# A change to a kernel

A Trainium2 kernel in raw Bass. Each change is traced through the code before it is run; then its result is given, and at the end why.

## The inputs

From the reference program:

~~~python
kernel_name = 'mk_conv_preact_d2_conv_nchw512_6231d8'
~~~

The reference program's inputs, by name, type and shape:

~~~text
x: float32 [16, 512, 32, 32]
L0_conv_q_w: float32 [512, 512]
L0_conv_kv_w: float32 [1024, 512]
L0_conv_dw_w: float32 [512, 1, 3, 3]
L0_conv_dw_b: float32 [512]
L0_conv_bn_gamma: float32 [512]
L0_conv_bn_beta: float32 [512]
L0_conv_bn_mean: float32 [512]
L0_conv_bn_var: float32 [512]
L0_conv_pw_w: float32 [512, 512, 1, 1]
L0_conv_pw_b: float32 [512]
L0_conv_proj_w: float32 [512, 512]
L0_conv_proj_b: float32 [512]
L0_conv_enh1_w: float32 [512, 512]
L0_conv_enh1_b: float32 [512]
L0_conv_enh2_w: float32 [512, 512]
L0_conv_enh2_b: float32 [512]
L1_conv_bias: float32 [512]
L1_conv_up_filter: float32 [12]
L1_conv_down_filter: float32 [12]
~~~

## The kernel

This version passes the check below. Parts that the changes do not touch are left out, as marked.

~~~python
from contextlib import ExitStack
import concourse.bass as bass
from concourse import mybir
F32 = mybir.dt.float32
F32R = mybir.dt.float32r
I32 = mybir.dt.int32
U32 = mybir.dt.uint32
ALU = mybir.AluOpType
ACT = mybir.ActivationFunctionType
AX = mybir.AxisListType
P = 128
B, C, H, W = 16, 512, 32, 32
N = H * W
CT = C // P
NT = N // P
HALF = 512
HEADS, POOL = 8, 7
AG = POOL * POOL
PAIR = 2 * AG
AGS = HEADS * AG
HD = C // HEADS
SCALE = float(HD) ** -0.5
GROUP = C // 32
GN_EPS, BN_EPS = 1e-5, 1e-5
SLOPE, CLAMP, ROOT2 = 0.2, 256.0, 2.0 ** 0.5
# ... lines 26 to 28 left out
MR, MC = 4, 8
PHASES = (2 * H + TAPS - 2) // 2
WH, WW = MR + 5, MC + 5
WIN_N = WH * WW
PT_N = 4 * MR * MC
ROWS, COLS = range(0, PHASES, MR), range(0, PHASES, MC)
PADH = 5 + ROWS[-1] + MR
SPANS = [(max(0, n - 5), max(0, 5 - n), min(W, n + MC) - max(0, n - 5)) for n in COLS]
PATCHES = [(m, n) for m in ROWS for n in COLS]
# ... lines 38 to 45 stand in the diff
NORM_PARTS = 6
COLS_AT = {ROWS_AT + POOL: (0, 1, 2), ROWS_AT + POOL + 1: (3, 4), ROWS_AT + POOL + 2: (5, 6)}
POOL_XT = (3, 5, 7)
# ... lines 49 to 54 left out
Z_AT = {ITEMS * pair + SECTION_PATCHES[z][-1] // 2 + 2: (pair, z) for pair in range(2) for z in range(3)}
Z_LAST = (1, 2)
def z_bank(pair, z, c):
    return 2 * ((3 * pair + z) % 2) + c
def down_part(p):
# ... lines 60 to 62 left out
    return (z, slice(k_lo - first, k_hi - first), slice(l_lo, l_hi),
            slice(k_lo - k0, k_hi - k0), slice(l_lo - l0, l_hi - l0))
def build(nc, x, wq, wk, wvT, pwT, projT, proj, w1T, w2T, dw_w, dw_b, bn_g, bn_b, bn_m, bn_v, pw_b,
          proj_b, enh1_b, enh2_b, bias, up_f, down_f, out, agent_dram, filt_dram):
    with ExitStack() as ctx:
        def sb(name, shape, dt=F32):
            return ctx.enter_context(nc.sbuf_tensor(name, shape, dt))
        def overlay(name, shape):
            with nc.sbuf_tensor(name, shape, F32) as full:
                pass
            return full, sb(name + "_r", shape, F32R)
        def sem(name):
            return ctx.enter_context(nc.semaphore(name))
        w_q, w_k, w_vT, w_projT, w_p1 = [sb(n, [P, CT, C]) for n in ("w_q", "w_k", "w_vT", "w_projT", "w_p1")]
# ... lines 77 to 83 stand in the diff
        par = sb("par", [P, 8, CT])
        tapb = sb("tapb", [P, CT])
        b1p = sb("b1p", [P, CT])
        area = sb("area", [P, POOL, POOL])
        xin = sb("xin", [P, CT, N])
        xn, xn_r = overlay("xn", [P, CT, N])
        x2, x2_r = overlay("x2", [P, CT, N])
        reg_m, reg_m_r = overlay("reg_m", [P, HEADS // 2, C])
# ... lines 92 to 97 left out
        mix_out = prep[0:AG, MIX:MIX + C]
        mix_in = prep[:, MIX + C:MIX + C + CT * AG].rearrange("p (t i j) -> p t i j", i=POOL, j=POOL)
        pwo = prep[:, AGS + 3 * CT * AG:AGS + 4 * CT * AG].rearrange("p (t a) -> p t a", a=AG)
        xwin, reg_f = overlay("xwin", [P, RING, C])
        f_hi = reg_f[0:PAIR]
        reg_a, reg_a_r = overlay("reg_a", [P, NT * C + NT * AGS + 3 * CT * AGS])
        def part(start, *shape, of=reg_a):
            n = 1
            for k in shape:
                n *= k
            names = "abcd"[:len(shape)]
            return of[:, start:start + n].rearrange(f"p ({' '.join(names)}) -> p {' '.join(names)}",
                                                       **dict(zip(names, shape)))
        xT, pT = part(0, NT, C), part(NT * C, NT, AGS)
        pxT = part(NT * (C + AGS), CT, AGS)
        g_k_hi, g_q_hi = [part(NT * (C + AGS) + k * CT * AGS, CT, AGS, of=reg_a_r) for k in (1, 2)]
        g_k_lo = reg_m_r[:].rearrange("p t c -> p (t c)")[:, AGS:AGS + CT * AGS].rearrange("p (t a) -> p t a", t=CT)
        x_ring = [reg_f[:, 0:2], reg_f[:, 2:4], part(NT * (C + AGS), 2, C, of=reg_a_r)]
        BAND_N = PADH * WW
        XPAD = CT * len(COLS) * BAND_N
        xpad_run = part(0, CT, len(COLS), BAND_N)
        xpad = part(0, CT, len(COLS), BAND_N).rearrange("p t n (h w) -> p t n h w", w=WW)
        LOW = 2 * len(COLS) * BAND_N
        f_lo = part(LOW, CT, C, of=reg_a_r)[0:PAIR]
        m_lo = part(LOW + CT * C, CT, C, of=reg_a_r)[0:PAIR]
# ... lines 123 to 128 stand in the diff
        qT_hi = reg_y_r[:, CT * N:2 * CT * N].rearrange("p (n t s) -> p n t s", n=NT, t=4)
        qT_lo = x2_r[:].rearrange("p c (h t s) -> p (c h) t s", h=2, t=4)
        kmax_run, ksum_run = reg_y[:, 0:AGS], reg_y[:, AGS:2 * AGS]
        qp = reg_y[:, 2 * AGS:6 * AGS].rearrange("p (s a) -> p s a", s=4)
        g_q_lo = reg_y_r[:, 6 * AGS:(6 + CT) * AGS].rearrange("p (t a) -> p t a", t=CT)
        YPT = RING * HALF
        rowsum = reg_y[:, YPT:YPT + CT * POOL * W].rearrange("p (t i w) -> p t i w", t=CT, i=POOL)
        CPAD = YPT + CT * POOL * W
# ... lines 137 to 142 stand in the diff
        at_in = reg_y[0:PAIR, ATI:ATI + CT * P].rearrange("p (t d) -> p t d", t=HEADS // 2)
        kmax = sb("kmax", [PAIR, HEADS // 2])
        ones = sb("ones", [P, 1])
        krec = sb("krec", [PAIR, HEADS // 2])
        qmax, qsum = sb("qmax", [P, 2, HEADS]), sb("qsum", [P, 2, HEADS])
        bns = sb("bns", [P, CT, 2, 6])
        stat = sb("stat", [P, CT, 2])
        gs = sb("gs", [P, CT, 2])
        small = sb("small", [P, 8, CT])
        nv, ny, nt1, nt2 = [small[:, k, :] for k in range(4)]
        rstd, shift = [small[:, 4 + k, :] for k in range(2)], [small[:, 6 + k, :] for k in range(2)]
        idle = [sb(f"idle{j}", [P, 8]) for j in range(2)]
        carried = [0, 0]
        fzero = x2[0:2, 1, HALF:HALF + FILT]
        frow = [x2[0:WIN_N, 2, 2 * MR * j:2 * MR * j + 2 * MR] for j in range(2)]
        fcol = [x2[0:WIN_N, 3, 2 * MC * j:2 * MC * j + 2 * MC] for j in range(2)]
        psum = ctx.enter_context(nc.psum_tensor("psum", [P, 8, HALF], F32))
# ... lines 160 to 166 left out
        v_op, v_tap, v_p1, v_b1, v_dn, v_bias = [sem(n) for n in ("v_op", "v_tap", "v_p1", "v_b1", "v_dn", "v_bias")]
# ... lines 168 to 176 left out
            sem("pn_ready"), sem("mix_made"), sem("mix_ready"), sem("mix_stored"), sem("mix_loaded"))
        pw_ready, pwo_ready = sem("pw_ready"), sem("pwo_ready")
        at_stored, at_loaded, at_turned, at_ready = sem("at_stored"), sem("at_loaded"), sem("at_turned"), sem("at_ready")
# ... lines 180 to 185 stand in the diff
        sk_made, sT_ready, kmax_run_ready = sem("sk_made"), sem("sT_ready"), sem("kmax_run_ready")
        kmax_turned, kmax_ready, kmax_spread = sem("kmax_turned"), sem("kmax_ready"), sem("kmax_spread")
# ... lines 188 to 200 left out
        win_made, win_ready = sem("win_made"), sem("win_ready")
        up_made, relu_ready, up_read = sem("up_made"), sem("relu_ready"), sem("up_read")
# ... lines 203 to 210 left out
        def row(v):
            return v.rearrange("(a n) -> a n", a=1)
        def token_tile(nt):
            start = 2 * P * (nt // 2) + nt % 2
            return slice(start, start + 2 * P - 1, 2)
# ... lines 216 to 224 stand in the diff
            return reg_y_r[:, 6 * AGS + HALF * k:6 * AGS + HALF * k + HALF]
        def pT_ring(n, k):
            if n % 4 < 2:
                return part(NT * (C + AGS) + AGS * (2 * (n % 4) + k), AGS, of=reg_a_r)
            return g_k_lo[:, 2 * (n % 4 - 2) + k, :]
        def xT_low_part(eng, n):
            return eng.tensor_tensor(xT_ring(n, 1), xT[:, n, :], xT_ring(n, 0).bitcast(F32), ALU.subtract)
# ... lines 232 to 234 left out
        def _(sp):
            def load_x(i, first=False):
                for t in range(CT):
                    sp.dma_start(xin[:, t, :], x[i].rearrange("(t p) n -> t p n", p=P)[t])\
                        .then_inc(x_first[t] if first else x_loaded, 16)
            def load_pw():
                sp.dma_start(w_pwT, tiles(pwT)).then_inc(pw_load, 16)
            def mix_bounce(i):
                sp.wait_ge(mix_ready, i + 1)
                sp.dma_start(agent_dram[1].rearrange("(a c) -> a c", a=AG), mix_out).then_inc(mix_stored, 16)
                sp.wait_ge(mix_stored, 16 * i + 16)
                sp.dma_start(mix_in.rearrange("p t i j -> p t (i j)"),
                             agent_dram[1].rearrange("(t p a) -> p t a", t=CT, p=P)).then_inc(mix_loaded, 16)
            def agent_bounce(i, first=False):
                sp.wait_ge(pwo_ready, i + 1)
                sp.dma_start(agent_dram[0].rearrange("(t p a) -> p t a", t=CT, p=P), pwo).then_inc(at_stored, 16)
                sp.wait_ge(at_stored, 16 * i + 16)
                if not first:
                    sp.wait_ge(at_turned, i)
                for hh in range(2):
                    src = agent_dram[0].rearrange("(t h i d) -> h i t d", t=HEADS // 2, h=2, i=AG)[hh]
                    sp.dma_start(at_in[AG * hh:AG * hh + AG, :, HD * hh:HD * hh + HD], src).then_inc(at_loaded, 16)
            def store(b, pair, half):
                sp.wait_ge(z_ready, 12 * b + 6 * pair + (4 if half == 0 else 6))
                for c in range(2):
                    t = 2 * pair + c
                    sp.dma_start(out[b].rearrange("(t p) n -> t p n", p=P)[t, :, HALF * half:HALF * half + HALF],
                                 x2[:, t, HALF * half:HALF * half + HALF]).then_inc(x2_moved, 16)
            load_x(0, first=True)
            sp.wait_ge(pool_setup, 1)
            sp.dma_start(m_bias[0:AG, :], row(proj_b).broadcast_to([AG, C])).then_inc(row_load, 16)
            sp.dma_start(x2[0:AG, 0, 0:C], row(enh2_b).broadcast_to([AG, C])).then_inc(x2_moved, 16)
            sp.dma_start(filt_dram, fzero).then_inc(f_store, 16)
            sp.wait_ge(f_store, 16)
            for j, f in enumerate((up_f, down_f)):
                sp.dma_start(filt_dram[j:j + 1, 16:16 + TAPS], row(f)).then_inc(f_store, 16)
            sp.wait_ge(f_store, 48)
            for j in range(2):
                for dst, start, steps in ((frow[j], 10, [[2, WH], [0, WW], [1, 2 * MR]]),
                                          (fcol[j], 2, [[0, WH], [2, WW], [1, 2 * MC]])):
                    sp.dma_start(dst,
                                 bass.AP(tensor=filt_dram.tensor, offset=FILT * j + start, ap=steps)).then_inc(f_load, 16)
            mix_bounce(0)
# ... lines 278 to 291 stand in the diff
                    mix_bounce(b + 1)
                store(b, 1, 0)
# ... lines 294 to 296 left out
            with sp.Fori(0, B - 1, 1) as b:
                image(b, True)
            image(B - 1, False)
            sp.wait_ge(x2_moved, 16 + 16 * 8 * B)
        @block.gpsimd
        def _(pool):
            links = [0]
            def link(ins, base, carried=True):
                links[0] += 1
                ins.then_inc(pchain, 1)
                pool.wait_ge(pchain, base + links[0])
                if not carried:
                    carry(pool, 0)
            pool.memset(ident[:], 0.0)
# ... lines 311 to 316 stand in the diff
            for i, (r0, r1) in enumerate(WIN):
                for par_j in range(2):
# ... lines 319 to 321 left out
            link(pool.affine_select(out=ident[:], in_=ident[:], compare_op=ALU.not_equal, fill=1.0, base=0,
                                    pattern=[[-1, P]], channel_multiplier=1), 0)
# ... lines 324 to 342 stand in the diff
                    ins = pool.tensor_scalar(pooled[:, t], pooled[:, t], rstd[0][:, t:t + 1],
                                             shift[0][:, t:t + 1], ALU.mult, ALU.add)
                ins.then_inc(pn_ready, 1)
                pool.wait_ge(mix_loaded, 16 * i + 16)
                carry(pool, 0)
                link(pool.memset(cpad, 0.0), base, carried=False)
                for t in range(CT):
                    ins = pool.tensor_copy(cpad[:, t, 1:1 + POOL, 1:1 + POOL], mix_in[:, t])
                link(ins, base)
                pool.wait_ge(v_tap, 1)
                for k in range(9):
                    win = cpad[:, :, k // 3:k // 3 + POOL, k % 3:k % 3 + POOL]
                    tap = tapw[:, :, k:k + 1].rearrange("p t (a b) -> p t a b", a=1).broadcast_to([P, CT, POOL, POOL])
                    if k == 0:
                        link(pool.tensor_tensor(conv, win, tap, ALU.mult), base)
                    else:
                        link(pool.tensor_tensor(ctmp, win, tap, ALU.mult), base)
                        link(pool.tensor_tensor(conv, conv, ctmp, ALU.add), base)
                c3 = conv.rearrange("p t i j -> p t (i j)")
                tb = tapb[:].rearrange("p (t o) -> p t o", o=1).broadcast_to([P, CT, AG])
                link(pool.tensor_tensor(c3, c3, tb, ALU.add), base, carried=False)
                pool.tensor_scalar(c3, c3, 0.0, None, ALU.max).then_inc(conv_ready, 1)
            agent_conv(0, 0)
            assert links[0] == PCHAIN_BEFORE, ("PCHAIN_BEFORE", links[0])
            def image(b, ahead):
                links[0] = 0
                base = PCHAIN_BEFORE + PCHAIN_IMAGE * b
                for n in range(NT):
                    pool.wait_ge(qrec_ready, NT * b + n + 1)
                    e = qp[:, n % 4, :].rearrange("p (h a) -> p h a", h=HEADS)
                    r = qsum[:, n % 2, :].rearrange("p (h o) -> p h o", o=1).broadcast_to([P, HEADS, AG])
                    pool.tensor_tensor(e, e, r, ALU.mult).then_inc(qp_ready, 1)
# ... lines 375 to 390 left out
                carry(pool, 0)
                border(0)
                border(1)
                for i in range(8):
                    nh, f = i // 4, i % 4
                    cs = slice(HALF * nh, HALF * nh + HALF)
                    pool.wait_ge(h1_full, 8 * b + i + 1)
# ... lines 398 to 408 stand in the diff
                image(b, True)
            image(B - 1, False)
        @block.scalar
        def _(act):
            def copy(out_, in_, scale=1.0):
                return act.activation(out_, in_, ACT.Copy, scale=scale)
            def norm_x(i, t):
                act.wait_ge(norm_ready, i + 1)
                act.activation(xn[:, t, :], xin[:, t, :], ACT.Identity, scale=rstd[0][:, t:t + 1],
                               bias=shift[0][:, t:t + 1]).then_inc(xn_ready, 1)
            def turn_agents(i):
                act.wait_ge(at_turned, i + 1)
                copy(at_bd, psum[:, 1, 0:AGS].rearrange("p (t a) -> p t a", a=PAIR), SCALE).then_inc(at_ready, 1)
            def g_copy(i, g):
                act.wait_ge(g_made, 8 * i + g + 1)
                copy((g_k_hi if g < CT else g_q_hi)[:, g % CT, :], psum[:, 4 + g % 4, 0:AGS]).then_inc(g_high, 1)
            def x_split(i, n):
# ... lines 426 to 429 left out
                copy(ring(n, 0), xn[:, :, token_tile(n)]).then_inc(x_high, 1)
# ... lines 431 to 433 left out
            for dst, src, loaded in ((pw_in, proj, p1_load), (p1_in, w1T, p1_load), (w_pwT, pwT, pw_load), (w_k[:], wk, kq_load),
                                     (w_q[:], wq, kq_load), (w_vT[:], wvT, v_load), (w_projT[:], projT, proj_load),
                                     (w2_in, w2T, w2_load)):
                act.dma_start(dst, tiles(src)).then_inc(loaded, 16)
# ... lines 438 to 444 left out
            def image(b, ahead):
                def xT_copy(n):
                    act.wait_ge(xT_made, NT * b + n + 1)
                    copy(xT[:, n, :], psum[:, 4, :]).then_inc(xT_ready[0], 1)
                def sT_copy(n):
                    act.wait_ge(sk_made, NT * b + n + 1)
                    copy(pT[:, n, :], psum[:, n % 2, 0:AGS]).then_inc(sT_ready, 1)
# ... lines 452 to 457 left out
                def xT_split(n):
# ... lines 459 to 463 left out
                    copy(xT_ring(n, 0), xT[:, n, :]).then_inc(xT_high, 1)
                def p_split(n):
                    act.wait_ge(kexp_ready, NT * b + n + 1)
                    copy(pT_ring(n, 0), pT[:, n, :]).then_inc(p_high, 1)
                def px_copy(t):
                    act.wait_ge(px_made, 4 * b + t + 1)
                    copy(pxT[:, t, :], psum[:, PX_BANKS[t], 0:AGS]).then_inc(px_ready, 1)
                def qT_copy(n):
                    act.wait_ge(qT_made, NT * b + n + 1)
                    copy(qT_hi[0:PAIR, n], psum[0:PAIR, 6, :].rearrange("p (t n) -> p t n", t=4))\
# ... lines 474 to 500 left out
                for t in range(4):
                    act.wait_ge(f_made, 4 * b + t + 1)
                    copy(f_hi[:, t, :], psum[0:PAIR, 4 + t, :], krec[:, t:t + 1]).then_inc(f_ready, 1)
                for t in range(1, 4):
                    act.wait_ge(m_made, 4 * b + t + 1)
                    copy(m_hi[:, t, :], psum[0:PAIR, t, :], krec[:, t:t + 1]).then_inc(m_high, 1)
                for i in range(8):
                    nh, f = i // 4, i % 4
                    act.wait_ge(h1_made, 8 * b + i + 1)
                    act.activation(h1_hi[:, f, HALF * nh:HALF * nh + HALF], psum[:, (4 + i) % 8, :], ACT.Relu,
                                   bias=b1p[:, f:f + 1]).then_inc(h1_ready, 1)
                def pad(t, n):
                    c0, at, cn = SPANS[n]
                    act.activation(xpad[:, t, n, 5:5 + H, at:at + cn],
                                   x2[:, t, :].rearrange("p (h w) -> p h w", h=H)[:, :, c0:c0 + cn],
                                   ACT.Identity, scale=rstd[1][:, t:t + 1], bias=shift[1][:, t:t + 1])\
                        .then_inc(xpad_ready[0], 1)
                act.wait_ge(norm1_ready, 2 * b + 1)
                for n in range(len(COLS)):
# ... lines 520 to 526 stand in the diff
                        .then_inc(relu_ready, 1)
                win_copy(0)
                win_copy(1)
                relu(0)
                for s in range(STEPS):
                    if s + 2 < STEPS:
                        win_copy(s + 2)
                    if s + 1 < STEPS:
# ... lines 535 to 554 left out
        def _(dve):
            links = [0]
            def link(ins, base, carried=True):
                links[0] += 1
                ins.then_inc(chain, 1)
                dve.wait_ge(chain, base + links[0])
                if not carried:
                    carry(dve, 1)
            def rsqrt(v, y, base, part=None):
                a, c = nt1[:, 0:v.shape[1]], nt2[:, 0:v.shape[1]]
                if part in (None, 0):
                    link(dve.tensor_scalar(a.bitcast(U32), v.bitcast(U32), 1, None, ALU.logical_shift_right), base)
                    link(dve.tensor_scalar(y.bitcast(I32), a.bitcast(I32), -1.0, float(0x5F3759DF), ALU.mult, ALU.add), base)
                    link(dve.tensor_scalar(v, v, -0.5, None, ALU.mult), base)
                for step in range(1, 4):
                    if part in (None, step):
                        link(dve.tensor_tensor(a, y, v, ALU.mult), base)
                        link(dve.tensor_tensor(c, a, y, ALU.mult), base)
                        link(dve.scalar_tensor_tensor(y, c, 1.5, y, ALU.add, ALU.mult), base)
            def bn_stats(src, t, half):
                return dve.bn_stats(bns[:, t, half, :], src[:, t, HALF * half:HALF * half + HALF])
            def channel_stats(tiles_, base, ready):
                for t in tiles_:
                    ins = dve.bn_aggr(stat[:, t, :], bns[:, t])
                ts = slice(tiles_[0], tiles_[-1] + 1)
                link(ins, base)
                link(dve.tensor_tensor(nt1[:, 0:len(tiles_)], stat[:, ts, 0], stat[:, ts, 0], ALU.mult), base)
                dve.tensor_tensor(stat[:, ts, 1], stat[:, ts, 1], nt1[:, 0:len(tiles_)], ALU.add).then_inc(ready, 1)
            def group_norm(made, i, bank, which, tiles_, base, ready, part=None):
                n = len(tiles_)
                ts = slice(tiles_[0], tiles_[-1] + 1)
                if part in (None, 0):
                    dve.wait_ge(made, i + 1)
                    dve.tensor_copy(gs[:, ts, :].rearrange("p t s -> p (t s)"), psum[:, bank, 0:2 * n])\
# ... lines 589 to 592 left out
                if part is None:
                    rsqrt(nv[:, 0:n], rstd[which][:, ts], base)
                elif 1 <= part <= 4:
                    rsqrt(nv[:, 0:n], rstd[which][:, ts], base, part - 1)
                if part in (None, NORM_PARTS - 1):
                    dve.scalar_tensor_tensor(shift[which][:, ts], gs[:, ts, 0], -1.0, rstd[which][:, ts], ALU.mult, ALU.mult)\
                        .then_inc(ready, 1)
            def pool_rows(i_img, i):
                r0, r1 = WIN[i]
                src = xin[:].rearrange("p t (h w) -> p t w h", h=H)[:, :, :, r0:r1]
                return dve.tensor_reduce(rowsum[:, :, i, :], src, AX.X, ALU.add)
# ... lines 604 to 607 left out
            def mix_copy(i, bank):
                dve.wait_ge(mix_made, i + 1)
                dve.tensor_copy(mix_out, psum[0:AG, bank, :]).then_inc(mix_ready, 1)
            def pwo_copy(i, bank, first=False):
# ... lines 612 to 614 left out
                dve.tensor_tensor(pwo, psum[:, bank, 0:CT * AG].rearrange("p (t a) -> p t a", t=CT),
                                  par[:, 5, :].rearrange("p (t o) -> p t o", o=1).broadcast_to([P, CT, AG]), ALU.add)\
                    .then_inc(pwo_ready, 1)
            def x_rest(i, n):
                dve.wait_ge(x_high, NT * i + n + 1)
                dve.tensor_tensor(ring(n, 1), xn[:, :, token_tile(n)], ring(n, 0).bitcast(F32), ALU.subtract)\
                    .then_inc(x_low, 1)
            def g_rest(i, g):
                dve.wait_ge(g_high, 8 * i + g + 1)
                hi, lo = (g_k_hi, g_k_lo) if g < CT else (g_q_hi, g_q_lo)
                dve.tensor_tensor(lo[:, g % CT, :], psum[:, 4 + g % 4, 0:AGS], hi[:, g % CT, :].bitcast(F32), ALU.subtract)\
# ... lines 626 to 643 left out
            link(dve.tensor_tensor(ny, ny, par[:, 1, :], ALU.mult), 0)
            link(dve.tensor_tensor(nt1, par[:, 0, :], par[:, 3, :], ALU.subtract), 0)
            link(dve.tensor_tensor(nt1, nt1, ny, ALU.mult), 0)
            link(dve.tensor_tensor(tapb[:], nt1, par[:, 2, :], ALU.add), 0)
            dve.tensor_tensor(tapw[:], tapw[:], ny.rearrange("p (t o) -> p t o", o=1).broadcast_to([P, CT, 9]),
                              ALU.mult).then_inc(v_tap, 1)
            mix_copy(0, 7)
            for t in range(CT):
                dve.wait_ge(pe_p1, t + 1)
                dve.tensor_copy(w_p1[:, t, :], psum[:, t, :]).then_inc(v_p1, 1)
# ... lines 654 to 665 stand in the diff
            pwo_copy(0, 5, first=True)
            dve.wait_ge(pe_dn, 1)
            dve.tensor_copy(op_dn[:].rearrange("p a b -> p (a b)"), psum[:, 6, 0:WIN_N]).then_inc(v_dn, 1)
            dve.wait_ge(w2_load, 16)
            link(dve.tensor_copy(flat(w_2T_hl[:, 0]), flat(w2_in)), 0)
            dve.tensor_tensor(flat(w_2T_hl[:, 1]), flat(w2_in), flat(w_2T_hl[:, 0]).bitcast(F32), ALU.subtract).then_inc(w_split, 1)
# ... lines 672 to 675 left out
            assert links[0] == CHAIN_BEFORE, ("CHAIN_BEFORE", links[0])
            def image(b, ahead):
                links[0] = 0
                base = CHAIN_BEFORE + CHAIN_IMAGE * b
# ... lines 680 to 690 left out
                def k_sub(n):
                    if n == 0:
                        dve.wait_ge(kmax_spread, b + 1)
                    dve.tensor_tensor(pT[:, n, :], pT[:, n, :], psum[:, 1, 0:AGS], ALU.subtract).then_inc(ksub_ready, 1)
# ... lines 695 to 697 left out
                def q_sub(n):
# ... lines 699 to 701 left out
                    dve.tensor_tensor(qp[:, n % 4, :].rearrange("p (h a) -> p h a", h=HEADS), s,
                                      qmax[:, n % 2, :].rearrange("p (h o) -> p h o", o=1).broadcast_to([P, HEADS, AG]),
                                      ALU.subtract).then_inc(qsub_ready, 1)
# ... lines 705 to 711 left out
                def qT_rest(n):
                    hi, src = qT_hi[0:PAIR, n], psum[0:PAIR, 6 + n % 2, :].rearrange("p (t n) -> p t n", t=4)
                    if n % 2:
                        dve.wait_ge(qT_made, NT * b + n + 1)
                        dve.tensor_copy(hi, src).then_inc(qT_ready[1], 1)
                    dve.wait_ge(qT_ready[n % 2], 4 * b + n // 2 + 1)
                    dve.tensor_tensor(qT_lo[0:PAIR, n], src, hi.bitcast(F32), ALU.subtract).then_inc(qT_low, 1)
# ... lines 719 to 765 left out
                for hh in range(2):
                    r, c = slice(HD * hh, HD * hh + HD), slice(AG * hh, AG * hh + AG)
# ... lines 768 to 772 left out
                def rest(low, high, src, t, ready, n):
                    dve.wait_ge(ready, n)
                    return dve.scalar_tensor_tensor(low[:, t, :], src, krec[:, t:t + 1], high[:, t, :].bitcast(F32),
                                                    ALU.mult, ALU.subtract)
# ... lines 777 to 779 left out
                link(dve.scalar_tensor_tensor(m_tmp, psum[0:PAIR, 0, :], krec[:, 0:1], m_bias[:], ALU.mult, ALU.add), base)
                link(dve.tensor_copy(m_hi[:, 0, :], m_tmp), base)
                link(dve.tensor_tensor(m_lo[:, 0, :], m_tmp, m_hi[:, 0, :].bitcast(F32), ALU.subtract), base, carried=False)
# ... lines 783 to 792 left out
                def pad(t, n):
                    c0, at, cn = SPANS[n]
                    dve.tensor_scalar(xpad[:, t, n, 5:5 + H, at:at + cn],
                                      x2[:, t, :].rearrange("p (h w) -> p h w", h=H)[:, :, c0:c0 + cn],
                                      rstd[1][:, t:t + 1], shift[1][:, t:t + 1], ALU.mult, ALU.add)\
                        .then_inc(xpad_ready[1], 1)
                for i in range(NT):
                    t, cs = i // 2, slice(HALF * (i % 2), HALF * (i % 2) + HALF)
                    dve.wait_ge(o_made, NT * b + i + 1)
                    dve.tensor_tensor(x2[:, t, cs], psum[:, (4 + i) % 8, :], xin[:, t, cs], ALU.add).then_inc(x2_ready, 1)
                    if i:
                        dve.wait_ge(x2_ready, NT * b + i)
                        ins = bn_stats(x2, (i - 1) // 2, (i - 1) % 2)
# ... lines 806 to 814 left out
                link(bn_stats(x2, CT - 1, 1), base, carried=False)
                channel_stats(range(2, CT), base, stat1_ready)
                def leaky(s):
# ... lines 818 to 823 stand in the diff
                    dve.tensor_scalar(y, y, CLAMP / ROOT2, -CLAMP / ROOT2, ALU.min, ALU.max).then_inc(y_ready, 1)
                def z_add(pair, z):
                    dve.wait_ge(z_made, 6 * b + 3 * pair + z + 1)
                    if z:
                        dve.wait_ge(z_ready, 12 * b + 6 * pair + 2 * z)
                    r0, r1 = SECTION_ROWS[z]
                    for c in range(2):
# ... lines 831 to 836 stand in the diff
                        z_add(*Z_AT[s])
                    if 0 <= s - NORM1_AT < NORM_PARTS:
                        group_norm(gstat1_ready, 2 * b + 1, 3, 1, range(2, CT), base, norm1_ready, s - NORM1_AT)
# ... lines 840 to 868 left out
                if ahead:
# ... lines 870 to 873 left out
                    assert links[0] == CHAIN_IMAGE, ("CHAIN_IMAGE", links[0])
# ... lines 875 to 878 left out
        def _(pe):
            def mm(out_, lhsT, rhs, start, stop, **kw):
                return pe.matmul(out_, lhsT, rhs, start=start, stop=stop, **kw)
            def mm3(out_, a_hi, a_lo, b_hi, b_lo, first, last):
                mm(out_, a_hi, b_lo, first, False)
                mm(out_, a_lo, b_hi, False, False)
                return mm(out_, a_hi, b_hi, False, last)
            def group_stats(i, bank, tiles_, ready, made):
                pe.wait_ge(ready, i + 1)
                ts = slice(tiles_[0], tiles_[-1] + 1)
                mm(psum[:, bank, 0:2 * len(tiles_)], gmean[:], stat[:, ts, :].rearrange("p t s -> p (t s)"), True, True)\
                    .then_inc(made, 1)
            def mix(i, bank):
                pe.wait_ge(pn_ready, i + 1)
                for t in range(CT):
                    ins = mm(psum[0:AG, bank, P * t:P * t + P], pooled[:, t].rearrange("p i j -> p (i j)"), ident[:],
                             True, True)
                ins.then_inc(mix_made, 1)
            def pointwise(i, bank):
                pe.wait_ge(pw_load, 16 * (i + 1))
                pe.wait_ge(conv_ready, i + 1)
                for o in range(CT):
                    for k in range(CT):
                        ins = mm(psum[:, bank, AG * o:AG * o + AG], w_pwT[:, k, P * o:P * o + P],
                                 conv[:, k].rearrange("p i j -> p (i j)"), k == 0, k == CT - 1)
                ins.then_inc(pw_ready, 1)
            def turn_agents(i):
                pe.wait_ge(at_loaded, 32 * (i + 1))
                for t in range(HEADS // 2):
                    ins = pe.transpose(psum[:, 1, PAIR * t:PAIR * t + PAIR], at_in[:, t, :], ident[0:PAIR, 0:PAIR])
                ins.then_inc(at_turned, 1)
            def fold_agents(i, prior):
                pe.wait_ge(at_ready, i + 1)
                for g in range(8):
                    prior(g)
                    w = w_k if g < CT else w_q
                    for t in range(HEADS // 2):
                        ins = mm(psum[:, 4 + g % 4, PAIR * t:PAIR * t + PAIR], w[:, t, P * (g % CT):P * (g % CT) + P],
# ... lines 917 to 922 left out
            for m in range(CT):
                for k in range(CT):
                    ins = mm(psum[:, m, :], pw_in[:, k, P * m:P * m + P], p1_in[:, k, :], k == 0, k == CT - 1)
                ins.then_inc(pe_p1, 1)
            pe.wait_ge(par_load, 16 * 9)
            for m in range(CT):
                for k in range(CT):
                    ins = mm(psum[:, 6, m:m + 1], p1_in[:, k, P * m:P * m + P], par[:, 7, k:k + 1], k == 0, k == CT - 1)
# ... lines 931 to 933 left out
            pe.wait_ge(v_op, 1)
            pe.transpose(psum[:, 6, 0:WIN_N], x2[0:WIN_N, 1, 0:PT_N], ident[0:WIN_N, 0:WIN_N]).then_inc(pe_dn, 1)
# ... lines 936 to 946 left out
                if g >= 4:
                    pe.wait_ge(g_low, g - 3)
# ... lines 949 to 954 stand in the diff
                def k_scores(n):
                    if n >= 2:
                        pe.wait_ge(sT_ready, NT * b + n - 1)
                    pe.wait_ge(x_low, NT * b + n + 1)
                    for k in range(CT):
                        ins = mm3(psum[:, n % 2, 0:AGS], ring(n, 0)[:, k, :], ring(n, 1)[:, k, :],
                                  g_k_hi[:, k, :], g_k_lo[:, k, :], k == 0, k == CT - 1)
                    ins.then_inc(sk_made, 1)
                def turn_max():
                    pe.wait_ge(kmax_run_ready, b + 1)
                    for t in range(4):
                        ins = pe.transpose(psum[0:PAIR, 0, P * t:P * t + P], kmax_run[:, PAIR * t:PAIR * t + PAIR], ident[:])
                    ins.then_inc(kmax_turned, 1)
                def spread_max():
                    pe.wait_ge(kmax_ready, b + 1)
                    for t in range(4):
                        ins = mm(psum[:, 1, PAIR * t:PAIR * t + PAIR], kmax[:, t:t + 1].broadcast_to([PAIR, P]),
                                 ident[0:PAIR, 0:PAIR], True, True)
                    ins.then_inc(kmax_spread, 1)
                def turn_x(n):
# ... lines 975 to 978 left out
                    for k in range(CT):
                        ins = pe.transpose(psum[:, 4 + n % 2, P * k:P * k + P], xn[:, k, token_tile(n)], ident[:])
                    ins.then_inc(xT_made, 1)
                def q_scores(n):
# ... lines 983 to 986 left out
                    for k in range(CT):
                        ins = mm3(psum[:, 2 + n % 2, 0:AGS], ring(n, 0)[:, k, :], ring(n, 1)[:, k, :],
                                  g_q_hi[:, k, :], g_q_lo[:, k, :], k == 0, k == CT - 1)
                    ins.then_inc(sq_made, 1)
                def aggregate_x(n):
# ... lines 992 to 1000 left out
                    for t in range(CT):
                        ts = slice(P * t, P * t + P)
                        ins = mm3(psum[:, PX_BANKS[t], 0:AGS], xT_ring(n, 0)[:, ts], xT_ring(n, 1)[:, ts],
# ... lines 1004 to 1008 left out
                def turn_q(n):
# ... lines 1010 to 1012 left out
                    for t in range(4):
                        ins = pe.transpose(psum[0:PAIR, 6 + n % 2, P * t:P * t + P],
                                           qp[:, n % 4, PAIR * t:PAIR * t + PAIR], ident[:])
# ... lines 1016 to 1034 left out
                for t in range(4):
                    for k in range(CT):
                        ins = mm(psum[:, 0, PAIR * t:PAIR * t + PAIR], w_vT[:, k, P * t:P * t + P],
# ... lines 1038 to 1040 left out
                for t in range(4):
                    ins = mm(psum[0:PAIR, 1, t:t + 1], ksum_run[:, PAIR * t:PAIR * t + PAIR], ones[:], True, True)
                ins.then_inc(ksum_made, 1)
                pe.wait_ge(agg_ready, b + 1)
                for t in range(4):
# ... lines 1046 to 1049 left out
                    mm(psum[0:PAIR, 4 + t, :], agg[:, t, :], w_p1[:, t, :], True, True).then_inc(f_made, 1)
                for t in range(4):
# ... lines 1052 to 1055 left out
                    mm(psum[0:PAIR, t, :], agg[:, t, :], w_projT[:, t, :], True, True).then_inc(m_made, 1)
                for i in range(8):
# ... lines 1058 to 1065 left out
                    ns, fs = slice(4 * nh, 4 * nh + 4), slice(P * f, P * f + P)
                    for t in range(4):
                        ins = mm3(psum[:, (4 + i) % 8, :], f_hi[:, t, fs], f_lo[:, t, fs],
                                  qT_hi[0:PAIR, ns, t, :], qT_lo[0:PAIR, ns, t, :], t == 0, t == 3)
                    ins.then_inc(h1_made, 1)
                for i in range(NT):
# ... lines 1072 to 1074 left out
                    bank = psum[:, (4 + i) % 8, :]
                    for t in range(4):
                        mm3(bank, qT_hi[0:PAIR, i, t, :], qT_lo[0:PAIR, i, t, :], m_hi[:, t, :], m_lo[:, t, :], t == 0, False)
                    for k in range(CT):
                        ts = slice(P * i, P * i + P)
                        ins = mm3(bank, h1_hi[:, k, ts], h1_lo[:, k, ts], w_2T_hl[:, 0, k, :], w_2T_hl[:, 1, k, :],
                                  False, k == CT - 1)
                    ins.then_inc(o_made, 1)
                    if i == 5:
                        pe.wait_ge(x2_ready, NT * b + 4)
                        group_stats(2 * b, 7, range(2), stat1_ready, gstat1_ready)
# ... lines 1086 to 1091 stand in the diff
                        for c in range(2):
                            at = P * (2 * j + c)
                            ins = pe.transpose(psum[0:WIN_N, 4 + s % 2, at:at + P],
                                               xpad_run[:, 2 * pair + c, n // MC, WW * m:WW * (m + WH)], ident[:])
                    ins.then_inc(win_made, 1)
                def up(s):
# ... lines 1098 to 1105 stand in the diff
                    for j in range(2):
                        p = 2 * item + j
                        z, ks, ls, ws, wl = down_part(p)
                        first, last = p == SECTION_PATCHES[z][0], p == SECTION_PATCHES[z][-1]
                        if first and 3 * pair + z >= 2:
                            pe.wait_ge(z_ready, 12 * b + 2 * (3 * pair + z) - 2)
                        if first and (pair, z) == (0, 1):
                            pe.wait_ge(gs_read[1], 2 * b + 2)
                        if first and (pair, z) == (1, 0) and ahead:
                            pe.wait_ge(gs_read[0], b + 2)
                        if first and (pair, z) == (1, 1) and ahead:
                            pe.wait_ge(mix_ready, b + 2)
                        for c in range(2):
                            out_ = psum[:, z_bank(pair, z, c), :].rearrange("p (k l) -> p k l", l=W)[:, ks, ls]
                            at = P * (2 * j + c)
                            ins = mm(out_, ypt[:, s % RING, at:at + P], op_dn[:, ws, wl], first, last, skip_group_check=True)
                        if last:
                            ins.then_inc(z_made, 1)
                pe.wait_ge(border_ready, CT * b + 2)
                for j in range(2):
# ... lines 1126 to 1132 stand in the diff
                        pe.wait_ge(x2_ready, NT * b + NT)
                    if s + 2 == ITEMS:
                        pe.wait_ge(border_ready, CT * (b + 1))
                        for j in range(2):
                            pe.wait_ge(xpad_ready[j], 2 * len(COLS) * (b + 1))
                    if s + 2 < STEPS:
                        cut(s + 2)
                    if s + 1 < STEPS:
# ... lines 1141 to 1155 left out
                        pointwise(b + 1, 0)
                    if s == TURN_AT:
                        turn_agents(b + 1)
# ... lines 1159 to 1165 stand in the diff
                            pe.wait_ge(g_low, 8 * (b + 1) + g - 3)
                    fold_agents(b + 1, prior)
# ... lines 1168 to 1170 left out
def kernel(**inputs):
# ... lines 1172 to 1177 left out
    arrays = {
        "x": a("x").reshape(B, C, N),
        "wq": a("L0_conv_q_w"), "wk": kv[:C], "wvT": kv[C:].T,
        "pwT": a("L0_conv_pw_w").reshape(C, C).T,
        "projT": a("L0_conv_proj_w").T, "proj": a("L0_conv_proj_w"),
        "w1T": a("L0_conv_enh1_w").T, "w2T": a("L0_conv_enh2_w").T,
        "dw_w": a("L0_conv_dw_w").reshape(C, 9), "dw_b": a("L0_conv_dw_b"),
# ... lines 1185 to 1188 left out
        "bias": a("L1_conv_bias"), "up_f": a("L1_conv_up_filter")[::-1], "down_f": a("L1_conv_down_filter"),
# ... lines 1190 to 1193 left out
    out = nc.dram_tensor("out", (B, C, N), F32, kind="ExternalOutput").ap()
    agent_dram = nc.dram_tensor("agent_scratch", (2, C * AG), F32, kind="Internal").ap()
# ... lines 1196 to 1198 left out
    return got.reshape(B, C, H, W)
~~~

## The check

Each version is built for the chip and then run in the instruction-level simulator with its race detector on. The run must end, and the outputs must be finite and agree with the reference within bounds. A version can fail by a data race, a semaphore race, a deadlock, NaN or inf, wrong values, a read of memory that it has not written, or a refusal by the build. The simulator fills memory that was never written with NaN and refuses most reads of bytes that still belong to an earlier tile.

## Change 1, to the kernel above

~~~diff
--- before.py
+++ after.py
@@ -38,8 +38,8 @@
 ITEMS = len(PATCHES) // 2
 STEPS = 2 * ITEMS
 RING = 4
-CHAIN_BEFORE, CHAIN_IMAGE = 36, 77
-PCHAIN_BEFORE, PCHAIN_IMAGE = 24, 27
+CHAIN_BEFORE, CHAIN_IMAGE = 37, 77
+PCHAIN_BEFORE, PCHAIN_IMAGE = 24, 30
 STAT1_AT, NORM1_AT, PAD1_AT = 1, 2, 8
 BN_AT, ROWS_AT, STAT_AT, NORM_AT, XN_AT = 4, 12, 17, 18, 24
 MIX_AT, PW_AT, TURN_AT = 27, 42, 47
@@ -77,7 +77,8 @@
         w_2T_hl = sb("w_2T_hl", [P, 2, CT, C], F32R)
         ident = sb("ident", [P, P])
         gmean = sb("gmean", [P, P])
-        op_up = sb("op_up", [WIN_N + 2, 2, PT_N])
+        op_up = sb("op_up", [WIN_N + 2, PT_N])
+        op_up_hl = sb("op_up_hl", [WIN_N + 2, 2, PT_N], F32R)
         op_dn = sb("op_dn", [PT_N, WH, WW])
         m_bias = sb("m_bias", [PAIR, C])
         tapw = sb("tapw", [P, CT, 9])
@@ -123,6 +124,7 @@
         m_tmp = part(LOW + 2 * CT * C, C)[0:PAIR]
         h1_tmp = part(LOW + 2 * CT * C, 2, HALF)
         pw_in, p1_in, w2_in = [part(k * CT * C, CT, C) for k in range(3)]
+        op_in = part(3 * CT * C, PT_N)[0:WIN_N + 2]
         reg_y, reg_y_r = overlay("reg_y", [P, 2 * CT * N])
         h1_hi = reg_y_r[:, 0:CT * N].rearrange("p (t n) -> p t n", t=CT)
         h1_lo = xn_r
@@ -137,6 +139,9 @@
         cpad = reg_y[:, CPAD:CPAD + CT * (POOL + 2) ** 2].rearrange("p (t i j) -> p t i j", t=CT, i=POOL + 2)
         PWT = CPAD + CT * (POOL + 2) ** 2
         w_pwT = reg_y[:, PWT:PWT + CT * C].rearrange("p (t n) -> p t n", t=CT)
+        BIAS_ROWS = slice(96, WIN_N + 2)
+        BIAS = PWT + CT * C + CT * P
+        bias_in = reg_y[:, BIAS:BIAS + 2 * P]
         ypt = reg_y[:, 0:RING * HALF].rearrange("p (s c) -> p s c", c=HALF)
         agg = sb("agg", [P, HEADS // 2, PAIR])
         ATI = PWT + CT * C
@@ -180,6 +185,9 @@
         g_made = sem("g_made")
         g_high, g_low = sem("g_high"), sem("g_low")
         x_high, x_low = sem("x_high"), sem("x_low")
+        op_split, bias_place, bias2_load = sem("op_split"), sem("bias_place"), sem("bias2_load")
+        bias_high, bias_low = sem("bias_high"), sem("bias_low")
+        win_low = sem("win_low")
         xT_high, p_high, p_low, px_step = sem("xT_high"), sem("p_high"), sem("p_low"), sem("px_step")
         xT_low = [sem("xT_low_dve"), sem("xT_low_pool")]
         bias_load = sem("bias_load")
@@ -216,9 +224,11 @@
         def carry(eng, mine):
             k = carried[mine] % 8
             carried[mine] += 1
-            eng.tensor_tensor(idle[mine][:, k:k + 1], ident[:, 0:1], ident[:, 1:2], ALU.mult)
+            return eng.tensor_tensor(idle[mine][:, k:k + 1], ident[:, 0:1], ident[:, 1:2], ALU.mult)
         def ring(n, k):
             return x_ring[n % 3][:, k, :].rearrange("p (t s) -> p t s", t=CT)
+        def xwin_hi(s):
+            return reg_f[0:WIN_N, s % 2, :]
         def xT_ring(n, k):
             if n % 3 < 2:
                 return reg_f[:, 2 * (n % 3) + k, :]
@@ -278,14 +288,14 @@
             agent_bounce(0, first=True)
             def image(b, ahead):
                 sp.wait_ge(px_made, CT * (b + 1))
-                for pair in range(2):
-                    sp.dma_start(xwin[WIN_N + pair:WIN_N + pair + 1].rearrange("p k (j c) -> p (k j) c", j=2),
-                                 bass.AP(tensor=bias.tensor, offset=2 * P * pair, ap=[[0, 2 * RING], [1, 2 * P]]))\
-                        .then_inc(bias_load, 16)
+                sp.dma_start(xwin[WIN_N:WIN_N + 1].rearrange("p k (j c) -> p (k j) c", j=2),
+                             bass.AP(tensor=bias.tensor, offset=0, ap=[[0, 2 * RING], [1, 2 * P]])).then_inc(bias_load, 16)
                 if ahead:
                     sp.wait_ge(x2_ready, 8 * b + 8)
                     load_x(b + 1)
                     load_pw()
+                sp.wait_ge(bias_place, b + 1)
+                sp.dma_start(bias_in[WIN_N + 1:WIN_N + 2, :], row(bias[2 * P:4 * P])).then_inc(bias2_load, 16)
                 store(b, 0, 0)
                 store(b, 0, 1)
                 if ahead:
@@ -311,6 +321,7 @@
             pool.memset(gmean[:], 1.0 / GROUP)
             pool.memset(ones[:], 1.0)
             pool.memset(op_up[:], 1.0)
+            pool.memset(op_in, 1.0)
             for t in (m_bias, agg):
                 pool.memset(t[:], 0.0)
             link(pool.memset(fzero, 0.0), 0)
@@ -324,19 +335,21 @@
             gv = gmean[:].rearrange("p (g c) -> p g c", c=GROUP)
             link(pool.affine_select(out=gv, in_=gv, compare_op=ALU.is_ge, fill=0.0, base=0,
                                     pattern=[[-GROUP, P // GROUP], [0, GROUP]], channel_multiplier=1), 0)
-            pool.affine_select(out=op_up[:, 0], in_=op_up[:, 0], compare_op=ALU.is_ge, fill=0.0, base=WIN_N,
+            pool.affine_select(out=op_up[:], in_=op_up[:], compare_op=ALU.is_ge, fill=0.0, base=WIN_N,
                                pattern=[[0, PT_N]], channel_multiplier=-1)
-            pool.affine_select(out=op_up[:, 1], in_=op_up[:, 1], compare_op=ALU.is_ge, fill=0.0, base=-WIN_N - 1,
+            pool.affine_select(out=op_in, in_=op_in, compare_op=ALU.is_ge, fill=0.0, base=-WIN_N - 1,
                                pattern=[[0, PT_N]], channel_multiplier=1)
             pool.affine_select(out=gv, in_=gv, compare_op=ALU.is_ge, fill=0.0, base=GROUP - 1,
                                pattern=[[GROUP, P // GROUP], [0, GROUP]], channel_multiplier=-1).then_inc(pool_setup, 1)
-            def agent_conv(i, base):
+            def agent_conv(i, base, between=None):
                 pool.wait_ge(pool_ready, i + 1)
                 carry(pool, 0)
                 pool.memset(at_in, 0.0)
                 link(pool.tensor_tensor(pooled.rearrange("p t i j -> p t (i j)"), pooled.rearrange("p t i j -> p t (i j)"),
                                         area[:].rearrange("p i j -> p (i j)").rearrange("p (o n) -> p o n", o=1)
                                         .broadcast_to([P, CT, AG]), ALU.mult), base)
+                if between:
+                    between()
                 pool.wait_ge(norm_ready, i + 1)
                 carry(pool, 0)
                 for t in range(CT):
@@ -398,11 +411,28 @@
                     pool.tensor_tensor(h1_lo[:, f, cs], h1_tmp[:, i % 2, :], h1_hi[:, f, cs].bitcast(F32), ALU.subtract)\
                         .then_inc(h1_low, 1)
                 pool.wait_ge(x2_ready, NT * b + NT)
+                link(carry(pool, 0), base)
+                pool.memset(bias_in[BIAS_ROWS], 0.0).then_inc(bias_place, 1)
+                pool.wait_ge(bias_place, b + 1)
                 carry(pool, 0)
                 border(2)
                 border(3)
+                def bias_rows():
+                    pool.wait_ge(bias2_load, 16 * (b + 1))
+                    carry(pool, 0)
+                    src = bias_in[BIAS_ROWS].rearrange("p (o c) -> p o c", o=1).broadcast_to([WIN_N + 2 - 96, 2, 2 * P])
+                    for k, s_ in ((0, ITEMS), (1, ITEMS + 1)):
+                        hi, lo = [reg_f[BIAS_ROWS, 2 * h + s_ % 2, :].rearrange("p (j c) -> p j c", j=2) for h in range(2)]
+                        pool.wait_ge(up_made, STEPS * b + s_ - 1)
+                        link(carry(pool, 0), base)
+                        pool.tensor_copy(hi, src).then_inc(bias_high, 1)
+                        pool.wait_ge(bias_high, 2 * b + k + 1)
+                        pool.tensor_tensor(lo, src, hi.bitcast(F32), ALU.subtract).then_inc(bias_low, 1)
+                        pool.wait_ge(bias_low, 2 * b + k + 1)
                 if ahead:
-                    agent_conv(b + 1, base)
+                    agent_conv(b + 1, base, bias_rows)
+                else:
+                    bias_rows()
                 if ahead:
                     assert links[0] == PCHAIN_IMAGE, ("PCHAIN_IMAGE", links[0])
             with pool.Fori(0, B - 1, 1) as b:
@@ -520,7 +550,10 @@
                     pad(0, n)
                 def win_copy(s):
                     act.wait_ge(win_made, STEPS * b + s + 1)
-                    copy(xwin[0:WIN_N, s % RING, :], psum[0:WIN_N, 4 + s % 2, :]).then_inc(win_ready, 1)
+                    dst = xwin[0:WIN_N, s % RING, :] if s < ITEMS else xwin_hi(s)
+                    if ITEMS <= s < ITEMS + 2:
+                        act.wait_ge(bias_high, 2 * b + s - ITEMS + 1)
+                    copy(dst, psum[0:WIN_N, 4 + s % 2, :]).then_inc(win_ready, 1)
                 def relu(s):
                     act.wait_ge(up_made, STEPS * b + s + 1)
                     act.activation(ypt[:, s % RING, :], psum[:, 6 + s % 2, :], ACT.Relu, scale=1.0 - SLOPE)\
@@ -654,12 +687,15 @@
             dve.wait_ge(pe_b1, 1)
             dve.tensor_tensor(b1p[:], psum[:, 6, 0:CT], par[:, 6, :], ALU.add).then_inc(v_b1, 1)
             dve.wait_ge(f_load, 16 * 4)
-            for j, dst, gain in ((0, op_up[0:WIN_N, 0], 4.0), (0, op_up[0:WIN_N, 1], 4.0), (1, x2[0:WIN_N, 1, 0:PT_N], ROOT2)):
+            for j, dst, gain in ((0, op_up[0:WIN_N], 4.0), (0, op_in[0:WIN_N], 4.0), (1, x2[0:WIN_N, 1, 0:PT_N], ROOT2)):
                 ins = dve.scalar_tensor_tensor(
                     dst.rearrange("p (r s) -> p r s", r=2 * MR),
                     frow[j].rearrange("p (r o) -> p r o", o=1).broadcast_to([WIN_N, 2 * MR, 2 * MC]), gain,
                     fcol[j].rearrange("p (o s) -> p o s", o=1).broadcast_to([WIN_N, 2 * MR, 2 * MC]), ALU.mult, ALU.mult)
             ins.then_inc(v_op, 1)
+            dve.wait_ge(v_op, 1)
+            link(dve.tensor_copy(op_up_hl[:, 0], op_in), 0)
+            dve.tensor_tensor(op_up_hl[:, 1], op_in, op_up_hl[:, 0].bitcast(F32), ALU.subtract).then_inc(op_split, 1)
             dve.wait_ge(row_load, 16)
             dve.wait_ge(x2_moved, 16)
             dve.tensor_tensor(m_bias[0:AG, :], m_bias[0:AG, :], x2[0:AG, 0, 0:C], ALU.add).then_inc(v_bias, 1)
@@ -818,6 +854,12 @@
                     dve.wait_ge(relu_ready, STEPS * b + s + 1)
                     y = ypt[:, s % RING, :]
                     dve.scalar_tensor_tensor(y, psum[:, 6 + s % 2, :], SLOPE, y, ALU.mult, ALU.add).then_inc(up_read, 1)
+                def win_rest(s):
+                    dve.wait_ge(win_ready, STEPS * b + s + 1)
+                    if s < ITEMS + 2:
+                        dve.wait_ge(bias_low, 2 * b + s - ITEMS + 1)
+                    dve.tensor_tensor(reg_f[0:WIN_N, 2 + s % 2, :], psum[0:WIN_N, 4 + s % 2, :],
+                                      xwin_hi(s).bitcast(F32), ALU.subtract).then_inc(win_low, 1)
                 def clamp(s):
                     dve.wait_ge(up_read, STEPS * b + s + 1)
                     y = ypt[:, s % RING, :]
@@ -831,6 +873,8 @@
                         xs = x2[:, 2 * pair + c, W * r0:W * r1]
                         dve.tensor_tensor(xs, psum[:, z_bank(pair, z, c), 0:W * (r1 - r0)], xs, ALU.add).then_inc(z_ready, 1)
                 for s in range(STEPS):
+                    if ITEMS <= s + 2 < STEPS:
+                        win_rest(s + 2)
                     leaky(s)
                     clamp(s)
                     if s in Z_AT:
@@ -949,6 +993,7 @@
             fold_agents(0, first_prior)
             pe.wait_ge(v_bias, 1)
             pe.wait_ge(w_split, 1)
+            pe.wait_ge(op_split, 1)
             pe.wait_ge(v_load, 16)
             pe.wait_ge(proj_load, 16)
             def image(b, ahead):
@@ -1086,6 +1131,8 @@
                 def cut(s):
                     if s >= 2:
                         pe.wait_ge(win_ready, STEPS * b + s - 1)
+                    if s - 2 >= ITEMS:
+                        pe.wait_ge(win_low, ITEMS * b + s - 1 - ITEMS)
                     pair, item = s // ITEMS, s % ITEMS
                     for j in range(2):
                         m, n = PATCHES[2 * item + j]
@@ -1098,8 +1145,14 @@
                     pe.wait_ge(win_ready, STEPS * b + s + 1)
                     if s >= 2:
                         pe.wait_ge(up_read, STEPS * b + s - 1)
-                    rows, pair = slice(0, WIN_N + 2), s // ITEMS
-                    mm(psum[:, 6 + s % 2, :], op_up[:, pair, :], xwin[rows, s % RING, :], True, True).then_inc(up_made, 1)
+                    rows, bank = slice(0, WIN_N + 2), psum[:, 6 + s % 2, :]
+                    if s < ITEMS:
+                        ins = mm(bank, op_up[:], xwin[rows, s % RING, :], True, True)
+                    else:
+                        pe.wait_ge(win_low, ITEMS * b + s + 1 - ITEMS)
+                        ins = mm3(bank, op_up_hl[:, 0, :], op_up_hl[:, 1, :], reg_f[rows, s % 2, :], reg_f[rows, 2 + s % 2, :],
+                                  True, True)
+                    ins.then_inc(up_made, 1)
                 def down(s):
                     pe.wait_ge(y_ready, STEPS * b + s + 1)
                     pair, item = s // ITEMS, s % ITEMS
@@ -1126,7 +1179,7 @@
                     pe.wait_ge(xpad_ready[j], 2 * len(COLS) * b + len(COLS))
                 cut(0)
                 cut(1)
-                pe.wait_ge(bias_load, 32 * (b + 1))
+                pe.wait_ge(bias_load, 16 * (b + 1))
                 up(0)
                 for s in range(STEPS + 1):
                     if s == 0:
@@ -1159,7 +1212,7 @@
                 if ahead:
                     def prior(g):
                         if g < 2:
-                            pe.wait_ge(win_ready, STEPS * (b + 1))
+                            pe.wait_ge(win_low, ITEMS * (b + 1))
                         elif g < 4:
                             pe.wait_ge(up_read, STEPS * (b + 1))
                         else:
~~~

### Trace

1. The diff, in order.
 - Constants: `CHAIN_BEFORE` 37, `PCHAIN_IMAGE` 30.
 - `op_up` becomes [119,128]; new `op_up_hl` [119,2,128] F32R; `op_in` in `reg_a` at 6144; `bias_in` in `reg_y` over rows 96..118.
 - Six new semaphores; `carry` returns its instruction; new `xwin_hi`.
 - SP: the bias DMA fills row 117 only; a second DMA fills `bias_in` row 118.
 - Pool: memset and select of `op_in`, memset of `bias_in`, `bias_rows`, the `between` hook.
 - ACT: `win_copy` destination. DVE: operator split, `win_rest`.
 - PE: waits in `cut`, `up` and `prior`, the `op_split` wait, the new `bias_load` count.

2. Sizes. WH=9 and WW=13, so WIN_N=117. The `TAPS` line is left out; `TURN_AT`=47 fits TAPS=12, giving 37 phases, 10×5 patches, ITEMS=25, STEPS=50. The figures below use 25 and 50.

3. Link counts. DVE adds one link before the loop, `link(dve.tensor_copy(op_up_hl[:, 0], op_in), 0)`: 36+1=37. Pool adds `link(carry(pool, 0), base)` and two in `bias_rows`: 27+3=30. The prologue's `agent_conv(0, 0)` has no `between`, so 24 stands. All three match.

4. Space. `op_up` held 1024 B; the new pair holds 512+1024, so 512 B more. The visible allocations sum as follows: five weights 40960, `w_2T_hl` 16384, `ident` and `gmean` 1024, new operators 1536, `op_dn` 468, `m_bias` 2048, `tapw` 144, `par` to `area` 356, three 16384 B images 49152, `reg_m` 8192, `xwin` 8192, `reg_a` 47744, `reg_y` 32768, `agg` 1568, small tensors about 612. Total about 211148 B, against about 208 KiB, which the Trainium skill's SBUF page gives as usable on trn2. Where `prep` lives is in left-out lines, so the total cannot be completed. As a separate tensor it needs more than the roughly 2,200 B free before the change, so the passing version points to a view.

5. Is `op_in` clear of other tiles? `pw_in`, `p1_in`, `w2_in` end at 6144; `op_in` ends at 6272. `pT` spans 4096..7232 and covers it. The first `sT_copy` follows `sk_made` from PE, and PE passes `pe.wait_ge(op_split, 1)` before `image`. The reads precede the overwrite.

6. Operator contents. `op_up` keeps 1 where 117-p>=0, so row 117 is one and row 118 zero. `op_in` keeps 1 where p-118>=0, so row 118 is one and row 117 zero; DVE then writes rows 0..116 of both. DVE waits `f_load`, which follows `pool_setup`. The split waits `v_op`, the low half waits through the link.

7. Row 118 of `xwin` for s<25. `up` still reads `xwin[rows, s % RING, :]` with rows 0..118, but only row 117 is loaded now. Is row 118 unwritten? `xT_ring` returns `reg_f[:, 2 * (n % 3) + k, :]` for n%3<2: slots 0..3, all 128 partitions, at the same addresses. `xT_high` copies and `xT_low_part` fill them, and PE has consumed those before `px_made`. The row holds finite numbers times a zero weight. The bytes were last written under the F32R name; the code declares `reg_f` over `xwin` deliberately and both stay in use, so the bytes are written and finite. No printed line shows a refusal across names; this remains the residual risk.

8. `bias_in`. PWT=2944+324=3268, ATI=5316, BIAS=5828, end 6084 of 8192. `at_in` ends at 5828. `qT_hi` covers these columns on rows 0..97, overlapping rows 96 and 97. Pool's memset follows `pool.wait_ge(x2_ready, NT * b + NT)`, hence all `o_made` matmuls that read `qT_hi`. SP waits `bias_place` before the DMA of row 118; Pool waits `bias2_load` at 16(b+1). Start partition 96 with 23 rows is in range.

9. Slot change at s=25 and 26. Hi of 25 is slot 1 and lo slot 3, last used by s=21 and 23; Pool waits `up_made` 50b+24, so `up(23)` is done. Hi of 26 is slot 0 and lo slot 2, last used by 24 and 22; the wait is 50b+25, `up(24)`. Pool writes rows 96..118; ACT's `win_copy` waits `bias_high` 2b+1 or 2b+2, then overwrites rows 0..116. DVE's `win_rest` waits `bias_low` likewise. Rows 117 and 118 survive for later steps, since only rows 0..116 are written again.

10. Reuse at a middle step, s=27: hi slot 1 again, needing `up(25)`. ACT's `relu(25)` waits `up_made` 50b+26 at its step 24, before `win_copy(27)` at step 25. `win_rest(27)` waits `win_ready` 50b+28, which carries this to lo slot 3. At s=49 the same lines give `relu(47)`. Closed.

11. PSUM banks 4 and 5. `win_copy` and `win_rest` read one bank in turn through `win_ready`. `cut(27)` waits `win_ready` 50b+26 and `win_low` 25b+1, exactly `win_rest(25)`. `up(25)` waits `win_low` 25b+1 and `up(49)` waits 25b+25. `prior` for g<2 waits 25(b+1), the last `win_rest`. PSUM is one input of `win_rest`, SBUF the other: legal.

12. Can the engines lock? DVE step 23 opens with `win_rest(25)`: it needs `cut(25)` on PE and `bias_low` from Pool. Pool first needs `pool_ready`, whose column work ends at DVE step 21 by `COLS_AT`, then `up(23)`, which needs from DVE nothing later than `leaky(21)`. `bias_rows` for 26 needs `up(24)`, which needs `leaky(22)`. `norm_ready` comes later in DVE step 23, but `between()` precedes that wait in `agent_conv`. PE also waits for pair-1 `xpad_ready` before `cut(25)`; the DVE pad calls are left out, with `PAD1_AT`=8. SP reaches the bias DMA before any `store`. The last image calls `bias_rows()` directly. No cycle in the printed lines.

13. Steps after 23 on PE: `mix` at 27 needs `pn_ready`, after `norm_ready` from DVE step 23 and `up(24)`. `pointwise` at 42 and `turn_agents` at 47 rest on earlier DVE steps, as far as printed.

14. Arithmetic. The product is hi·lo + lo·hi + hi·hi, with bias split into hi and lo on row 118 against weight 1, whose low half is 0. `bias[2 * P:4 * P]` repeated over j matches `at = P * (2 * j + c)`. The `bias_load` count is one DMA per image, 16(b+1).

15. Next image. `x_split` overwrites slots 0 and 2 on ACT after `relu(49)`, which waited for `up(49)`; `x_rest`, which overwrites slots 1 and 3, waits `x_high`. Ordered.

16. Weighing. No certain fault appears. The riskiest new access is the two-deep hi/lo reuse of `reg_f`, closed by `act.wait_ge(up_made, STEPS * b + s + 1)` in `relu`; the next is row 118 of `xwin`, filled by the full-partition `xT_ring` writes under the overlaid name. The forecast is a pass.

Verdict before the run: it passes the check (chance of passing: 72 in 100).

### Result

The version read memory that it had not written, or went out of bounds.

~~~text
RuntimeError: Attempt to read data for sbuf tensor xwin (id: 30) accessed memory that's potentially conflicting with
  - xwin_r (line 69, 
~~~

## Trying a fix

Step 7 named this risk: `up` reads row 118 of `xwin` (id 30), but its bytes were last written as `xwin_r`, whose cut entry carries line 69. The F32 product for `s < ITEMS` must stop at row 117; `op_up` row 118 is zero, so no term is lost.

~~~diff
--- before.py
+++ after.py
@@ -1148,5 +1148,5 @@
                     rows, bank = slice(0, WIN_N + 2), psum[:, 6 + s % 2, :]
                     if s < ITEMS:
-                        ins = mm(bank, op_up[:], xwin[rows, s % RING, :], True, True)
+                        ins = mm(bank, op_up[0:WIN_N + 1], xwin[0:WIN_N + 1, s % RING, :], True, True)
                     else:
                         pe.wait_ge(win_low, ITEMS * b + s + 1 - ITEMS)
~~~

Rows 0 to 116 are written by `win_copy` as `xwin` and row 117 by the bias DMA, so the F32 read now touches nothing left by `xwin_r`. For pair 1 every row 0 to 118 is written as `reg_f` before `mm3`. No count, semaphore or space total moves. The remaining risk is a second fault behind the first: the handover from `xwin` to `reg_f` at steps 25 and 26, or an overlap in left-out lines. Both look ordered, so a pass is likely. Chance of passing: 81 in 100.

The patched version failed with a data race.

~~~text
RaceCondition: Single-core race (core 0)
READ(xwin_r) without proper synchronization with prior op WRITE(xwin_r) which is Activation instruction #165, but this READ is only synchronized with Activation instructions through #161.
Prior Instruction I-1084 : ACT Activation wait:S[bias_high]>=R[Activation_tmp_914] out=[dt.float32r@xwin_r_set+512:[[2048, 117], [1, 512]]] in=[dt.float32@psum_set+2560:[[4096, 117], [1, 512]], 0, 1, 0] func=ActivationFunctionType.Copy  update:S[win_ready]++1
Current Instruction I-450 :  PL TensorTensor wait:S[bias_high]>=R[Pool_tmp_447] out=[dt.float32r@xwin_r_set+198144:[[2048, 23], [1, 512]]] in=[dt.float32@reg_y_set+792260:[[8192, 23], [0, 2], [1, 256]], dt.float32@xwin_r_set+197120:[[2048, 23], [1, 512]]] op=AluOpType.subtract  update:S[bias_low]++1
~~~

### A second try, on top of the first

The first fault is gone: the conflict over `xwin` no longer shows, and a race that it hid does. Pool's I-450 reads `xwin_r` at 197120 = 96·2048+512, slot 1 from row 96, to write slot 3 at 198144. ACT's I-1084 is `win_copy(25)`, which writes slot 1 at 512, rows 0 to 116. Both wait for `bias_high`, the increment of Pool's `tensor_copy(hi, src)`, so rows 96 to 116 are overwritten while the low-half subtraction may still read them. The change's `act.wait_ge(bias_high, ...)` sets this off, at s=25 and likewise at s=26 in slot 0. ACT must wait until that read has ended, which `bias_low` with the same count signals. The wait in `win_rest` already uses `bias_low`.

~~~diff
--- before.py
+++ after.py
@@ -553,5 +553,5 @@
                     dst = xwin[0:WIN_N, s % RING, :] if s < ITEMS else xwin_hi(s)
                     if ITEMS <= s < ITEMS + 2:
-                        act.wait_ge(bias_high, 2 * b + s - ITEMS + 1)
+                        act.wait_ge(bias_low, 2 * b + s - ITEMS + 1)
                     copy(dst, psum[0:WIN_N, 4 + s % 2, :]).then_inc(win_ready, 1)
                 def relu(s):
~~~

Pool's subtraction completes before `bias_low` rises, so both of its accesses now precede `win_copy(25)` and `win_copy(26)`. Pool needs only `up_made` for steps 23 and 24 before these increments, not the delayed copies, so no cycle arises. Pool waits for each `bias_low` before raising the next, which keeps the count safe. Link counts and space stay. A further hidden race in the slot reuse or in left-out lines is the remaining risk; the printed orders look closed. Chance of passing: 84 in 100.

The patched version passed the check.

The run confirms both edits together; the patched version was not run on a chip. The new wait cures the race, since ACT writes only after Pool's read ends, and gives up the overlap of that copy with Pool's subtraction. It leaves the `bias_low` wait in `win_rest` implied by `win_ready`. "Pool needs only `up_made` for steps 23 and 24" is false: `x2_ready`, `bias2_load` and, where `ahead`, `pool_ready` come first. The lines that raise `pool_ready` are left out, so that no cycle arises is shown by the run, not by the printed lines alone.

## Why change 1 failed

The check states the first rule: most reads of bytes that still belong to an earlier tile are refused; the zero weight did not excuse this one. Before the change, the two bias DMAs wrote rows 117 and 118 in all four slots as `xwin`.

The second rule is that a semaphore orders only the work finished before its increment. `bias_high` covers the copy, not the later read.

On a chip (not run) the printed lines point to finite leftovers times a zero weight, ordered before `up` through PE's own earlier reads. Only the checker objects to this.

The trace in hindsight. Step 7 went wrong. It found that row 118 is still read under `xwin`, then let it pass with "No printed line shows a refusal across names". The check states that refusal outright. Finiteness was tested where ownership decides. The removed `for pair in range(2)` DMA showed what had given row 118 to `xwin`. Step 16 repeats the mistake: it takes the row as "filled by the full-partition `xT_ring` writes under the overlaid name".

Step 9 is wrong as well. It lists ACT's wait for `bias_high` and goes straight to the overwrite of rows 0..116, without asking whether Pool's next instruction still reads `hi`. The second run reported that overlap. The `lo` values at stake on rows 96..116 are later replaced by `win_rest`, so the overlap is a race although the product does not depend on it.

To carry over. When a change stops loading one row of an overlaid buffer, check every read whose slice still includes that row: a zero weight makes the product harmless only where the bytes are finite, and this check also wants them written under the name being read. When a wait guards an overwrite, check that its semaphore follows the last read, not just the write before it.
